# Rescheduled norm, routing and table steps, first-group down projection, and logits load in a hand-synchronised MoE kernel

A Trainium2 kernel in raw Bass, reviewed for correctness before it was run.

## The reference

~~~python
import numpy as np
import jax
import jax.numpy as jnp
def _softmax(x, axis=-1):
    return jax.nn.softmax(x, axis=axis)
def _gelu(x):
    return jax.nn.gelu(x, approximate=True)
def _silu(x):
    return jax.nn.silu(x)
def _sigmoid(x):
    return jax.nn.sigmoid(x)
def _layernorm(x, axis=-1, eps=1e-05):
    m = jnp.mean(x, axis=axis, keepdims=True)
    v = jnp.var(x, axis=axis, keepdims=True)
    return (x - m) / jnp.sqrt(v + eps)
def _scatter_add(tgt, idx, src, axis=0):
    return tgt.at[idx].add(src)
def _segment_sum(src, seg, n):
    return jax.ops.segment_sum(src, seg, n)
kernel_name = 'mk_cond_resid_d1_seqx_r8_198ce9'
def setup_inputs(seed: int=0):
    np.random.seed(seed)
    _w = jnp.asarray
    def _rec_inputs():
        import jax
        import jax.numpy as jnp
        _rk = jax.random.key(seed)
        x = 7.22e-05 + 1 * jax.random.normal(jax.random.fold_in(_rk, 1), (32, 128, 128), jnp.float32)
        _lenS = 128 - jax.random.randint(jax.random.fold_in(_rk, 7), (32,), 0, max(1, 128 // 4) + 1, jnp.int32)
        _lenS2 = 128 - jax.random.randint(jax.random.fold_in(_rk, 8), (32,), 0, max(1, 128 // 4) + 1, jnp.int32)
        cond_8 = -0.104238 + 1.01173 * jax.random.normal(jax.random.fold_in(_rk, 11), (32, 8), jnp.float32)
        return (x, cond_8)
    x, cond_8 = _rec_inputs()
    def _L0_cond_setup():
        import jax, jax.numpy as jnp
        import numpy as np
        TOP_K = 2
        NUM_MOE_LAYERS = 12
        def _gemma_mlp(x, gate_w, up_w, down_w):
            g = jnp.einsum('bsh,hi->bsi', x, gate_w)
            u = jnp.einsum('bsh,hi->bsi', x, up_w)
            return jnp.einsum('bsi,ih->bsh', jax.nn.gelu(g, approximate=True) * u, down_w)
        key = jax.random.key(seed)
        ks = jax.random.split(key, 8)
        B, S, H, I, E = (32, 32, 128, 512, 8)
        std = 0.02
        return {'x': jax.random.normal(ks[0], (B, S, H), jnp.float32), 'router_logits': jax.random.normal(ks[1], (B, E), jnp.float32), 'skill_gate': jax.random.normal(ks[2], (E, H, I), jnp.float32) * std, 'skill_up': jax.random.normal(ks[3], (E, H, I), jnp.float32) * std, 'skill_down': jax.random.normal(ks[4], (E, I, H), jnp.float32) * std, 'shared_gate': jax.random.normal(ks[5], (H, I), jnp.float32) * std, 'shared_up': jax.random.normal(ks[6], (H, I), jnp.float32) * std, 'shared_down': jax.random.normal(ks[7], (I, H), jnp.float32) * std}
    _L0_cond_all = _L0_cond_setup()
    _L0_cond_in = {k: v for k, v in _L0_cond_all.items() if k in ('skill_gate', 'skill_up', 'skill_down', 'shared_gate', 'shared_up', 'shared_down')}
    del _L0_cond_all
    return {'x': x, 'cond_8': cond_8, 'L0_cond_skill_gate': _L0_cond_in['skill_gate'], 'L0_cond_skill_up': _L0_cond_in['skill_up'], 'L0_cond_skill_down': _L0_cond_in['skill_down'], 'L0_cond_shared_gate': _L0_cond_in['shared_gate'], 'L0_cond_shared_up': _L0_cond_in['shared_up'], 'L0_cond_shared_down': _L0_cond_in['shared_down']}
def reference(x, cond_8, L0_cond_skill_gate, L0_cond_skill_up, L0_cond_skill_down, L0_cond_shared_gate, L0_cond_shared_up, L0_cond_shared_down):
    import jax
    import jax.numpy as jnp
    def _L0_cond_ref(x, router_logits, skill_gate, skill_up, skill_down, shared_gate, shared_up, shared_down):
        import jax, jax.numpy as jnp
        import numpy as np
        TOP_K = 2
        NUM_MOE_LAYERS = 12
        def _gemma_mlp(x, gate_w, up_w, down_w):
            g = jnp.einsum('bsh,hi->bsi', x, gate_w)
            u = jnp.einsum('bsh,hi->bsi', x, up_w)
            return jnp.einsum('bsi,ih->bsh', jax.nn.gelu(g, approximate=True) * u, down_w)
        B = x.shape[0]
        E = skill_gate.shape[0]
        rw = jax.nn.softmax(router_logits.astype(jnp.float32), axis=-1)
        w, sel = jax.lax.top_k(rw, TOP_K)
        w = w / w.sum(axis=-1, keepdims=True)
        w = w.astype(x.dtype)
        scale = 1.0 / NUM_MOE_LAYERS
        w = scale * w + (1.0 - scale) * jax.lax.stop_gradient(w)
        dense_w = jnp.zeros((B, E), x.dtype).at[jnp.arange(B)[:, None], sel].add(w)
        def step(acc, params):
            g, u, d, we = params
            return (acc + we[:, None, None] * _gemma_mlp(x, g, u, d), None)
        out, _ = jax.lax.scan(step, jnp.zeros_like(x), (skill_gate, skill_up, skill_down, dense_w.T))
        out = out + _gemma_mlp(x, shared_gate, shared_up, shared_down)
        return out
    x = x + _L0_cond_ref(x, cond_8, L0_cond_skill_gate, L0_cond_skill_up, L0_cond_skill_down, L0_cond_shared_gate, L0_cond_shared_up, L0_cond_shared_down)
    return x
_drawn_inputs = setup_inputs
def setup_inputs(seed=0):
    import zlib
    import numpy as np
    out = dict(_drawn_inputs(seed))
    spreads = {}
    factors = {'cond_8': 7.115,
     'L0_cond_skill_gate': 6.409,
     'L0_cond_skill_up': 6.323,
     'L0_cond_skill_down': 6.326,
     'L0_cond_shared_gate': 4.734,
     'L0_cond_shared_up': 4.652,
     'L0_cond_shared_down': 4.649}
    for name, (base, spread) in spreads.items():
        noise = np.random.default_rng([zlib.crc32(name.encode()), seed]).standard_normal(out[name].shape)
        drawn = base * np.exp(spread * noise) if base else spread * noise
        out[name] = jnp.asarray(drawn.astype(out[name].dtype))
    for name, factor in factors.items():
        out[name] = (out[name] * factor).astype(out[name].dtype)
    return out
~~~

## The kernel before

This version passed the check below.

~~~python
from contextlib import ExitStack
import concourse.bass as bass
from concourse import mybir
ALU = mybir.AluOpType
ACT = mybir.ActivationFunctionType
AX = mybir.AxisListType
F32 = mybir.dt.float32
F16 = mybir.dt.float16
BF16 = mybir.dt.bfloat16
I32 = mybir.dt.int32
U32 = mybir.dt.uint32
P = 128
TOP_K = 2
NUM_MOE_LAYERS = 12
EXP_MASK = 0x3F800000
SCALE_FIELD = 204
INV_FIELD = 254 - SCALE_FIELD
ONE_EXP = float(2 ** 23)
HIDDEN_SHIFT = float(2.0 ** -43)
NORM_FLOOR = float(2.0 ** -40)
ROW_FLOOR = NORM_FLOOR / P
def build(nc, xT, cond, skills, shared, outT):
    B, E = cond.shape
    H = xT.shape[0]
    S = xT.shape[1] // B
    W = shared.shape[1]
    I = W // 3
    C = I // P
    GR = 512 // S
    G = B // GR
    GN = GR * S
    assert H == P and S == P and I == GN and C == 4 and G == 8 and E == 8
    GATE, UP, DOWN = 0, 1, 2
    SH = G * C
    SK = B * TOP_K
    STEPS = SH + SK
    LAG = 6
    NH = LAG + 1
    N32 = 4
    XF, XA = 2, 5
    NG = 3
    ctx = ExitStack()
    with ctx:
        def sb(name, shape, dt):
            return ctx.enter_context(nc.sbuf_tensor(name, shape, dt))
        def ps(name, shape, dt=F32):
            return ctx.enter_context(nc.psum_tensor(name, shape, dt))
        def sem(name):
            return ctx.enter_context(nc.semaphore(name))
        xT32 = sb("xT32", [P, B * S], F32)
        x2 = sb("x2", [P, B, 2, S], F16)
        wsh32 = sb("wsh32", [P, W], F32)
        wsh = sb("wsh", [P, 3, 2, I], F16)
        wsk32 = sb("wsk32", [P, 3 * E * I], F32)
        wsk = sb("wsk", [P, 3 * 2 * E * I], F16)
        gel = sb("gel", [P, NG, GN], F32)
        h32 = sb("h32", [P, N32, GN], F32)
        h2 = sb("h2", [P, NH, C, 2, S], F16)
        zeros = sb("zeros", [P, GN], BF16)
        ones = sb("ones", [P, P], BF16)
        ident = sb("ident", [P, P], F32)
        parts = sb("parts", [P, E // 2], F32)
        floor = sb("floor", [P, 3 + XF], BF16)
        diag = sb("diag", [P, P], BF16)
        DC, GC, UC, XC, KC = 0, 1, 2, 3, 3 + G
        NS = 6 + G
        n_all = sb("n_all", [P, NS], F32)
        top = sb("top", [P, NS], F32)
        top2 = sb("top2", [P, NS], BF16)
        e_bits = sb("e_bits", [P, NS], U32)
        s_bits = sb("s_bits", [P, NS], I32)
        i_bits = sb("i_bits", [P, NS], I32)
        sc = s_bits[:, :].bitcast(F32)
        inv = i_bits[:, :].bitcast(F32)
        sh_gate = sb("sh_gate", [P, G], F32)
        sh_factor = sb("sh_factor", [P, G], F32)
        sh_inv = sb("sh_inv", [P, G], F32)
        sk_gate = sb("sk_gate", [P, G], F32)
        sk_factor = sb("sk_factor", [P, B, TOP_K], F32)
        sk_inv = sb("sk_inv", [P, G], F32)
        up_inv = sb("up_inv", [P, 1], F32)
        tmp_g = sb("tmp_g", [P, G], F32)
        tmp_k = sb("tmp_k", [P, 2, G], F32)
        logits = sb("logits", [B, E], F32)
        neg_max = sb("neg_max", [B, 1], F32)
        expv = sb("expv", [B, E], F32)
        expsum = sb("expsum", [B, 1], F32)
        rsum = sb("rsum", [B, 1], F32)
        probs = sb("probs", [B, E], F32)
        top_v = sb("top_v", [B, 8], F32)
        top_i = sb("top_i", [B, 8], U32)
        pair = sb("pair", [B, 1], F32)
        rpair = sb("rpair", [B, 1], F32)
        w_raw = sb("w_raw", [B, TOP_K], F32)
        w_live = sb("w_live", [B, TOP_K], F32)
        route = sb("route", [B, 2 * TOP_K], F32)
        warm = sb("warm", [B, 2], F32)
        ones32 = sb("ones32", [B, P], F32)
        spread = sb("spread", [B, B, 2 * TOP_K], F32)
        wexp = sb("wexp", [P, B, TOP_K], F32)
        PER_WORD = 2 * GR
        digit = sb("digit", [1, G, PER_WORD], F32)
        digits = sb("digits", [1, G, PER_WORD], F32)
        words_f = sb("words_f", [1, G], F32)
        words = sb("words", [1, G], I32)
        g_ps = [ps(f"g_ps{k}", [P, GN]) for k in range(2)]
        u_ps = [ps(f"u_ps{k}", [P, GN]) for k in range(2)]
        o_ps = [ps(f"o_ps{k}", [P, GN]) for k in range(2)]
        n_ps = [ps(f"n_ps{k}", [P, GN]) for k in range(2)]
        cond_in = sem("cond_in")
        x_in = [sem(f"x_in{n}") for n in range(4)]
        sh_in = [sem(f"sh_in{q}") for q in range(3)]
        sk_in = [sem(f"sk_in{q}") for q in range(3)]
        zeros_ok = sem("zeros_ok")
        zeroed = sem("zeroed")
        consts = sem("consts")
        r_negmax = sem("r_negmax")
        r_exp = sem("r_exp")
        r_step = sem("r_step")
        r_spread = sem("r_spread")
        r_routed = sem("r_routed")
        r_wexp = sem("r_wexp")
        r_words = sem("r_words")
        top_ok = sem("top_ok")
        part_ok = sem("part_ok")
        gram_ok = sem("gram_ok")
        diag_ok = sem("diag_ok")
        norm_ok = sem("norm_ok")
        n_red = sem("n_red")
        s_step = sem("s_step")
        scaled = sem("scaled")
        t_step = sem("t_step")
        tab_sh = sem("tab_sh")
        tab_sk = sem("tab_sk")
        x_hi_ok = sem("x_hi_ok")
        x_lo_ok = sem("x_lo_ok")
        sh_hi_ok = sem("sh_hi_ok")
        sh_lo_ok = sem("sh_lo_ok")
        sk_hi_ok = sem("sk_hi_ok")
        sk_lo_ok = sem("sk_lo_ok")
        g_ready = sem("g_ready")
        u_ready = sem("u_ready")
        gelu_ok = sem("gelu_ok")
        h_ok = sem("h_ok")
        hi_ok = sem("hi_ok")
        first_down = sem("first_down")
        lo_ok = sem("lo_ok")
        group_done = sem("group_done")
        row_done = sem("row_done")
        group_added = sem("group_added")
        row_added = sem("row_added")
        stored = sem("stored")
        FIRST, X_NEXT, K_GATE, X_REST, K_UP, K_DOWN = range(6)
        K_OF = (K_GATE, K_UP, K_DOWN)
        GRAMS = (K_GATE, K_UP)
        COLS = [(DC, XC + XF), (XC + XF, XC + XA), (KC, KC + 1), (XC + XA, XC + G), (KC + 1, KC + 2), (KC + 2, KC + 3)]
        def group(t):
            return t // C
        TOP_AT = {1: (2,), 3: (3, 4), 10: (5,), 11: (6, 7)}
        TOP_OF = {FIRST: 3 + XF, X_NEXT: 3 + XA, X_REST: 3 + G, K_DOWN: 4 + G}
        PART_AT = {14: 0, 16: 1, 18: 2, 20: 3}
        K_STEPS = [5, 10]
        MASK_AT = {3: X_NEXT, 9: K_GATE, 12: X_REST, 14: K_UP, 21: K_DOWN}
        SPREAD_AT = {4: X_NEXT, 10: K_GATE, 13: X_REST, 15: K_UP, 22: K_DOWN}
        ROUTE_AT = 6
        ROUTED_AT = 11
        TABLE_AT = {4: X_NEXT, 14: X_REST}
        SKILL_TABLES_AT = 24
        X_AT = {3: 0, 5: 2, 8: 3, 11: 4, 15: 5, 19: 6, 23: 7}
        X_NTH = {1: 1} | {j: n + 2 for n, j in enumerate(X_AT.values())}
        EG = 2
        PIECES = {12 + 2 * n: n for n in range(3 * E // EG)}
        def lag(t):
            return 3 if t < 12 else 4 if t < 18 else 5 if t < 24 else LAG
        def down_of(t):
            return t - lag(t)
        def x_part(j, part):
            return x2[:, j * GR:(j + 1) * GR, part, :]
        def x_full(j):
            return xT32[:, j * GN:(j + 1) * GN].rearrange("p (r s) -> p r s", r=GR)
        def piece_of(n):
            kind, g = divmod(n, E // EG)
            w = EG * I
            a = (kind * E // EG + g) * w
            hi, lo = ((2 * kind + part) * E * I + g * w for part in range(2))
            return kind, wsk32[:, a:a + w], wsk[:, hi:hi + w], wsk[:, lo:lo + w]
        wsk_bytes = wsk[:, :].bitcast(mybir.dt.uint8)
        def high_bits(ap):
            return ap.bitcast(BF16).rearrange("p (n two) -> p n two", two=2)[:, :, 1]
        def hidden_hi(t):
            return h2[:, t % NH, :, 0, :]
        def hidden_lo(t):
            return h2[:, t % NH, :, 1, :]
        def hidden_full(t):
            return h32[:, t % N32, :].rearrange("p (c s) -> p c s", c=C)
        block = ctx.enter_context(nc.Block())
        @block.sync
        def _(sp):
            for q in (GATE, UP, DOWN):
                sp.dma_start(wsh32[:, q * I:(q + 1) * I], shared[:, q * I:(q + 1) * I]).then_inc(sh_in[q], 16)
            for n, (a, b) in enumerate(((1, XF), (XF, XA), (XA, G))):
                sp.dma_start(xT32[:, a * GN:b * GN], xT[:, a * GN:b * GN]).then_inc(x_in[1 + n], 16)
            for q in (GATE, UP, DOWN):
                sp.dma_start(wsk32[:, q * E * I:(q + 1) * E * I], skills[:, q * E * I:(q + 1) * E * I]).then_inc(sk_in[q], 16)
            for j in range(G - 1):
                sp.wait_ge(row_added, GR * (j + 1))
                sp.dma_start(outT[:, j * GN:(j + 1) * GN], xT32[:, j * GN:(j + 1) * GN]).then_inc(stored, 16)
            for a, b in ((B - GR, B - 1), (B - 1, B)):
                sp.wait_ge(row_added, b)
                sp.dma_start(outT[:, a * S:b * S], xT32[:, a * S:b * S]).then_inc(stored, 16)
            sp.wait_ge(stored, 16 * (G + 1))
        @block.gpsimd
        def _(pool):
            nc.gpsimd.memset(zeros[:, :], 0.0).then_inc(zeros_ok, 1)
            nc.gpsimd.memset(ones32[:, :], 1.0).then_inc(consts, 1)
            nc.gpsimd.memset(ones[:, :], 1.0).then_inc(consts, 1)
            nc.gpsimd.memset(floor[:, :], ROW_FLOOR).then_inc(consts, 1)
            nc.gpsimd.memset(ident[:, :], 0.0).then_inc(zeroed, 1)
            pool.wait_ge(zeroed, 1)
            nc.gpsimd.affine_select(out=ident[:, :], in_=ident[:, :], compare_op=ALU.not_equal, fill=1.0, base=0,
                                    pattern=[[-1, P]], channel_multiplier=1).then_inc(consts, 1)
            for m in range(PER_WORD):
                last = nc.gpsimd.memset(digit[:, :, m], float(8 ** m))
            last.then_inc(consts, 1)
            def shared_tables(n):
                a, b = (0 if n == FIRST else COLS[n][0] - XC), COLS[n][1] - XC
                nth = (FIRST, X_NEXT, X_REST).index(n) + 1
                pool.wait_ge(scaled, n + 1)
                if n == FIRST:
                    nc.gpsimd.tensor_scalar(up_inv[:, :], inv[:, UC:UC + 1], 1.0 / HIDDEN_SHIFT, None, ALU.mult).then_inc(t_step, 1)
                nc.gpsimd.tensor_scalar(sh_factor[:, a:b], sc[:, XC + a:XC + b], HIDDEN_SHIFT, sc[:, GC:GC + 1], ALU.mult, ALU.mult)
                nc.gpsimd.tensor_scalar(sh_gate[:, a:b], inv[:, XC + a:XC + b], inv[:, GC:GC + 1], None, ALU.mult)
                pool.wait_ge(t_step, nth)
                nc.gpsimd.tensor_scalar(tmp_g[:, a:b], inv[:, XC + a:XC + b], up_inv[:, 0:1], inv[:, DC:DC + 1],
                                        ALU.mult, ALU.mult).then_inc(t_step, 1)
                pool.wait_ge(t_step, nth + 1)
                nc.gpsimd.tensor_tensor(sh_inv[:, a:b], tmp_g[:, a:b], sh_gate[:, a:b], ALU.mult).then_inc(tab_sh, 1)
            def skill_tables():
                ix, sx = inv[:, XC:XC + G], sc[:, XC:XC + G]
                pool.wait_ge(scaled, K_DOWN + 1)
                nc.gpsimd.tensor_scalar(tmp_k[:, 0, :], sx, HIDDEN_SHIFT, sc[:, KC:KC + 1], ALU.mult, ALU.mult)
                nc.gpsimd.tensor_scalar(tmp_k[:, 1, :], ix, inv[:, KC + 1:KC + 2], 1.0 / HIDDEN_SHIFT, ALU.mult, ALU.mult)
                nc.gpsimd.tensor_scalar(sk_gate[:, :], ix, inv[:, KC:KC + 1], inv[:, KC + 2:KC + 3], ALU.mult, ALU.mult).then_inc(t_step, 1)
                pool.wait_ge(t_step, 5)
                nc.gpsimd.tensor_tensor(sk_inv[:, :], tmp_k[:, 1, :], sk_gate[:, :], ALU.mult).then_inc(t_step, 1)
                pool.wait_ge(t_step, 6)
                nc.gpsimd.tensor_scalar(sk_gate[:, :], ix, inv[:, KC:KC + 1], None, ALU.mult)
                pool.wait_ge(r_wexp, 1)
                nc.gpsimd.tensor_tensor(sk_factor[:, :, :].rearrange("p (j r) k -> p j (r k)", r=GR),
                                        tmp_k[:, 0, :].unsqueeze(2).broadcast_to([P, G, GR * TOP_K]),
                                        wexp[:, :, :].rearrange("p (j r) k -> p j (r k)", r=GR), ALU.mult).then_inc(tab_sk, 1)
            shared_tables(FIRST)
            for t in range(C, STEPS):
                pool.wait_ge(hi_ok, t - C + 1)
                if t in X_AT:
                    pool.wait_ge(x_lo_ok, X_NTH[X_AT[t]])
                if t in PIECES:
                    pool.wait_ge(sk_lo_ok, PIECES[t] + 1)
                nc.gpsimd.tensor_tensor(hidden_lo(t), hidden_full(t), hidden_hi(t), ALU.subtract).then_inc(lo_ok, 1)
                if t in TABLE_AT:
                    shared_tables(TABLE_AT[t])
                if t == SKILL_TABLES_AT:
                    skill_tables()
        @block.scalar
        def _(act):
            act.dma_start(xT32[:, 0:GN], xT[:, 0:GN]).then_inc(x_in[0], 16)
            act.dma_start(logits[:, :], cond).then_inc(cond_in, 16)
            act.wait_ge(consts, 1)
            nc.scalar.activation(warm[:, 0:1], ones32[:, 0:1], ACT.Exp)
            act.wait_ge(r_negmax, 1)
            act.wait_ge(cond_in, 16)
            nc.scalar.activation(expv[:, :], logits[:, :], ACT.Exp, bias=neg_max[:, 0:1],
                                 accum_out=expsum[:, :]).then_inc(r_exp, 1)
            nc.scalar.activation(warm[:, 1:2], ones32[:, 0:1], ACT.Gelu_apprx_tanh)
            def shared_high(q):
                col = (GC, UC, DC)[q]
                nc.scalar.activation(wsh[:, q, 0, :], wsh32[:, q * I:(q + 1) * I], ACT.Copy,
                                     scale=sc[:, col:col + 1]).then_inc(sh_hi_ok, 1)
            def gelu(t):
                act.wait_ge(g_ready, t + 1)
                if t < C:
                    scale = 1.0
                elif t < SH:
                    scale = sh_gate[:, group(t):group(t) + 1]
                else:
                    scale = sk_gate[:, (t - SH) // 8:(t - SH) // 8 + 1]
                nc.scalar.activation(gel[:, t % NG, :], g_ps[t % 2][:, :], ACT.Gelu_apprx_tanh,
                                     scale=scale).then_inc(gelu_ok, 1)
            def cast(t):
                act.wait_ge(h_ok, t + 1)
                nc.scalar.copy(hidden_hi(t), hidden_full(t)).then_inc(hi_ok, 1)
            def x_high(j):
                act.wait_ge(scaled, (FIRST if j < XF else X_NEXT if j < XA else X_REST) + 1)
                nc.scalar.activation(x_part(j, 0), x_full(j), ACT.Copy, scale=sc[:, XC + j:XC + j + 1]).then_inc(x_hi_ok, 1)
            def skill_high(n):
                kind, w, hi, _ = piece_of(n)
                act.wait_ge(scaled, K_OF[kind] + 1)
                nc.scalar.activation(hi, w, ACT.Copy, scale=sc[:, KC + kind:KC + kind + 1]).then_inc(sk_hi_ok, 1)
            for t in range(STEPS):
                if t == C:
                    act.wait_ge(tab_sh, 1)
                if t == 2 * C:
                    act.wait_ge(tab_sh, 2)
                if t == XA * C:
                    act.wait_ge(tab_sh, 3)
                if t == SH:
                    act.wait_ge(tab_sk, 1)
                gelu(t)
                if t == 2:
                    act.wait_ge(scaled, FIRST + 1)
                    shared_high(GATE)
                    x_high(1)
                    shared_high(UP)
                if t == 3:
                    shared_high(DOWN)
                if t > C:
                    cast(t - 1)
                if t in X_AT:
                    x_high(X_AT[t])
                if t in PIECES:
                    skill_high(PIECES[t])
            cast(STEPS - 1)
        @block.vector
        def _(dve):
            def tops(col, src):
                nc.vector.tensor_reduce(top[:, col:col + 1], src, AX.X, ALU.max, apply_absolute_value=True).then_inc(top_ok, 1)
            def top_shared(q):
                dve.wait_ge(sh_in[q], 16)
                tops((GC, UC, DC)[q], wsh32[:, q * I:(q + 1) * I])
            def top_x(j):
                dve.wait_ge(x_in[0 if j == 0 else 1 if j < XF else 2 if j < XA else 3], 16)
                tops(XC + j, xT32[:, j * GN:(j + 1) * GN])
            def part_top(n):
                if n == 0:
                    dve.wait_ge(sk_in[DOWN], 16)
                nc.vector.tensor_reduce(parts[:, n:n + 1], wsk32[:, (2 * E + 2 * n) * I:(2 * E + 2 * n + 2) * I], AX.X, ALU.max,
                                        apply_absolute_value=True).then_inc(part_ok, 1)
            def mask(n):
                a, b = COLS[n]
                if n == K_DOWN:
                    dve.wait_ge(part_ok, E // 2)
                    tops(KC + DOWN, parts[:, :])
                if n not in GRAMS:
                    dve.wait_ge(top_ok, TOP_OF[n])
                    nc.vector.tensor_tensor(top2[:, a:b], top[:, a:b], top[:, a:b], ALU.mult).then_inc(diag_ok, 1)
                else:
                    kind = K_OF.index(n)
                    dve.wait_ge(gram_ok, kind + 1)
                    nc.vector.scalar_tensor_tensor(out=diag[:, :], in0=n_ps[0][:, 0:P], scalar=NORM_FLOOR,
                                                   in1=ident[:, :], op0=ALU.add, op1=ALU.mult).then_inc(diag_ok, 1)
            def scales(n):
                a, b = COLS[n]
                dve.wait_ge(norm_ok, n + 1)
                norm = n_ps[1][:, 0:b - a]
                if n in GRAMS:
                    norm = n_all[:, a:b]
                    nc.vector.tensor_reduce(norm, n_ps[1][:, 0:P], AX.X, ALU.max).then_inc(n_red, 1)
                    dve.wait_ge(n_red, K_OF.index(n) + 1)
                nc.vector.tensor_scalar(e_bits[:, a:b], norm.bitcast(U32), 1, EXP_MASK,
                                        ALU.logical_shift_right, ALU.bitwise_and).then_inc(s_step, 1)
                dve.wait_ge(s_step, n + 1)
                nc.vector.tensor_scalar(i_bits[:, a:b], e_bits[:, a:b], 1.0, INV_FIELD * ONE_EXP, ALU.mult, ALU.add)
                nc.vector.tensor_scalar(s_bits[:, a:b], e_bits[:, a:b], -1.0, SCALE_FIELD * ONE_EXP,
                                        ALU.mult, ALU.add).then_inc(scaled, 1)
                dve.wait_ge(scaled, n + 1)
            def x_low(j):
                dve.wait_ge(x_hi_ok, X_NTH[j])
                nc.vector.scalar_tensor_tensor(out=x_part(j, 1), in0=x_full(j), scalar=sc[:, XC + j:XC + j + 1],
                                               in1=x_part(j, 0), op0=ALU.mult, op1=ALU.subtract).then_inc(x_lo_ok, 1)
            def skill_low(n):
                kind, w, hi, lo = piece_of(n)
                dve.wait_ge(sk_hi_ok, n + 1)
                nc.vector.scalar_tensor_tensor(out=lo, in0=w, scalar=sc[:, KC + kind:KC + kind + 1], in1=hi,
                                               op0=ALU.mult, op1=ALU.subtract).then_inc(sk_lo_ok, 1)
            def shared_low(q, n):
                col = (GC, UC, DC)[q]
                dve.wait_ge(sh_hi_ok, n)
                nc.vector.scalar_tensor_tensor(out=wsh[:, q, 1, :], in0=wsh32[:, q * I:(q + 1) * I],
                                               scalar=sc[:, col:col + 1], in1=wsh[:, q, 0, :],
                                               op0=ALU.mult, op1=ALU.subtract).then_inc(sh_lo_ok, 1)
            def hidden(t):
                if t == C:
                    dve.wait_ge(tab_sh, 1)
                if t == XF * C:
                    dve.wait_ge(tab_sh, 2)
                if t == XA * C:
                    dve.wait_ge(tab_sh, 3)
                if t == SH:
                    dve.wait_ge(tab_sk, 1)
                dve.wait_ge(gelu_ok, t + 1)
                dve.wait_ge(u_ready, t + 1)
                if t < C:
                    nc.vector.tensor_tensor(h32[:, t % N32, :], gel[:, t % NG, :], u_ps[t % 2][:, :], ALU.mult).then_inc(h_ok, 1)
                    return
                if t - N32 < C:
                    dve.wait_ge(first_down, t - N32 + 1)
                else:
                    dve.wait_ge(lo_ok, t - N32 - C + 1)
                if t < SH:
                    factor = sh_factor[:, group(t):group(t) + 1]
                else:
                    b, k = divmod(t - SH, TOP_K)
                    factor = sk_factor[:, b, k:k + 1]
                nc.vector.scalar_tensor_tensor(out=h32[:, t % N32, :], in0=gel[:, t % NG, :], scalar=factor,
                                               in1=u_ps[t % 2][:, :], op0=ALU.mult, op1=ALU.mult).then_inc(h_ok, 1)
            def add_group(n):
                j = group(n * C)
                cols = xT32[:, j * GN:(j + 1) * GN]
                if n == 0:
                    dve.wait_ge(first_down, C)
                else:
                    dve.wait_ge(group_done, n)
                scale = 1.0 if n == 0 else sh_inv[:, j:j + 1]
                nc.vector.scalar_tensor_tensor(out=cols, in0=o_ps[n % 2][:, :], scalar=scale, in1=cols,
                                               op0=ALU.mult, op1=ALU.add).then_inc(group_added, 1)
            def add_row(b):
                cols = xT32[:, b * S:(b + 1) * S]
                dve.wait_ge(row_done, b + 1)
                dve.wait_ge(group_added, 1 + b // GR)
                nc.vector.scalar_tensor_tensor(out=cols, in0=o_ps[b % 2][:, 0:S], scalar=sk_inv[:, b // GR:b // GR + 1],
                                               in1=cols, op0=ALU.mult, op1=ALU.add).then_inc(row_added, 1)
            def probabilities():
                dve.wait_ge(r_exp, 1)
                nc.vector.reciprocal(rsum[:, :], expsum[:, :]).then_inc(r_step, 1)
                dve.wait_ge(r_step, 1)
                nc.vector.tensor_scalar(probs[:, :], expv[:, :], rsum[:, 0:1], None, ALU.mult).then_inc(r_step, 1)
                dve.wait_ge(r_step, 2)
                nc.vector.max(top_v[:, :], probs[:, :]).then_inc(r_step, 1)
                dve.wait_ge(r_step, 3)
                nc.vector.max_index(top_i[:, :], top_v[:, :], probs[:, :]).then_inc(r_step, 1)
                nc.vector.tensor_tensor(pair[:, :], top_v[:, 0:1], top_v[:, 1:2], ALU.add).then_inc(r_step, 1)
            def routing_weights():
                dve.wait_ge(r_step, 5)
                nc.vector.tensor_copy(route[:, TOP_K:], top_i[:, 0:TOP_K]).then_inc(r_step, 1)
                nc.vector.reciprocal(rpair[:, :], pair[:, :]).then_inc(r_step, 1)
                dve.wait_ge(r_step, 7)
                nc.vector.tensor_scalar(w_raw[:, :], top_v[:, 0:TOP_K], rpair[:, 0:1], None, ALU.mult).then_inc(r_step, 1)
                dve.wait_ge(r_step, 8)
                nc.vector.tensor_scalar(w_live[:, :], w_raw[:, :], 1.0 / NUM_MOE_LAYERS, None, ALU.mult).then_inc(r_step, 1)
                dve.wait_ge(r_step, 9)
                nc.vector.scalar_tensor_tensor(out=route[:, 0:TOP_K], in0=w_raw[:, :], scalar=1.0 - 1.0 / NUM_MOE_LAYERS,
                                               in1=w_live[:, :], op0=ALU.mult, op1=ALU.add).then_inc(r_step, 1)
            def routing_spread():
                dve.wait_ge(r_step, 10)
                for q in range(2 * TOP_K):
                    nc.vector.tensor_scalar(spread[:, :, q], ident[0:B, 0:B], route[:, q:q + 1], None, ALU.mult).then_inc(r_spread, 1)
            def routed_tables():
                routed = n_ps[1][:, P:P + 2 * TOP_K * B].rearrange("p (b q) -> p b q", b=B)
                dve.wait_ge(r_routed, 1)
                nc.vector.tensor_copy(wexp[:, :, :], routed[:, :, 0:TOP_K]).then_inc(r_wexp, 1)
                nc.vector.tensor_tensor(digits[:, :, :].rearrange("p j (r k) -> p (j r) k", k=TOP_K), routed[0:1, :, TOP_K:],
                                        digit[:, :, :].rearrange("p j (r k) -> p (j r) k", k=TOP_K), ALU.mult).then_inc(r_words, 1)
                dve.wait_ge(r_words, 1)
                nc.vector.tensor_reduce(words_f[:, :], digits[:, :, :], AX.X, ALU.add).then_inc(r_words, 1)
                dve.wait_ge(r_words, 2)
                nc.vector.tensor_copy(words[:, :], words_f[:, :]).then_inc(r_words, 1)
            dve.wait_ge(cond_in, 16)
            nc.vector.tensor_reduce(neg_max[:, :], logits[:, :], AX.X, ALU.max, negate=True).then_inc(r_negmax, 1)
            dve.wait_ge(consts, 5)
            probabilities()
            for q in (GATE, UP, DOWN):
                top_shared(q)
            top_x(0)
            top_x(1)
            mask(FIRST)
            for t in range(STEPS):
                hidden(t)
                if t - 1 in X_AT:
                    x_low(X_AT[t - 1])
                if t - 1 in PIECES:
                    skill_low(PIECES[t - 1])
                if t == 0:
                    scales(FIRST)
                if t in PART_AT:
                    part_top(PART_AT[t])
                if t in TOP_AT:
                    for j in TOP_AT[t]:
                        top_x(j)
                if t == 2:
                    shared_low(GATE, 1)
                    x_low(1)
                    shared_low(UP, 2)
                if t == C:
                    shared_low(DOWN, 3)
                if t in SPREAD_AT:
                    scales(SPREAD_AT[t])
                if t in MASK_AT:
                    mask(MASK_AT[t])
                if t == C - 1:
                    routing_weights()
                    routing_spread()
                if t == ROUTED_AT:
                    routed_tables()
                if t == 7:
                    add_group(0)
                n, c = divmod(down_of(t - 1), C)
                if c == C - 1 and 1 <= n < G and down_of(t - 1) != down_of(t - 2):
                    add_group(n)
                b, k = divmod(t - SH - LAG - 1, TOP_K)
                if k == TOP_K - 1 and b >= 0:
                    add_row(b)
            for b in range((STEPS - SH - LAG - 1) // TOP_K, B):
                add_row(b)
        @block.tensor
        def _(pe):
            def keep_warm(n):
                for _ in range(n):
                    nc.tensor.matmul(g_ps[1][:, :], zeros[:, 0:P], zeros[:, :], start=True, stop=True)
            def gram(out, src, start):
                n = src.shape[1] // P
                for i in range(n):
                    block_ap = high_bits(src[:, i * P:(i + 1) * P])
                    last = nc.tensor.matmul(out, block_ap, block_ap, start=(start and i == 0), stop=(i == n - 1),
                                            skip_group_check=True)
                return last
            def spread_norms(n):
                a, b = COLS[n]
                pe.wait_ge(diag_ok, n + 1)
                if n not in GRAMS:
                    sums = n_ps[1][:, 0:b - a]
                    nc.tensor.matmul(sums, ones[:, :], floor[:, 0:b - a], start=True, stop=False)
                    nc.tensor.matmul(sums, ones[:, :], top2[:, a:b], start=False, stop=True).then_inc(norm_ok, 1)
                else:
                    nc.tensor.matmul(n_ps[1][:, 0:P], ones[:, :], diag[:, :], start=True, stop=True).then_inc(norm_ok, 1)
            def gate_up_first(c, q):
                out = (g_ps, u_ps)[q][c % 2][:, :]
                if c >= 2:
                    pe.wait_ge(gelu_ok if q == GATE else h_ok, c - 1)
                nc.tensor.matmul(out, wsh32[:, q * I + c * P:q * I + (c + 1) * P], xT32[:, 0:GN],
                                 start=True, stop=True).then_inc((g_ready, u_ready)[q], 1)
            def down_first(c):
                pe.wait_ge(h_ok, c + 1)
                nc.tensor.matmul(o_ps[0][:, :], wsh32[:, DOWN * I + c * P:DOWN * I + (c + 1) * P],
                                 h32[:, c % N32, :], start=(c == 0), stop=(c == C - 1)).then_inc(first_down, 1)
            def half_shared(t, q):
                j, c = group(t), t % C
                xh, xl = x_part(j, 0), x_part(j, 1)
                out = (g_ps, u_ps)[q][t % 2][:, :].rearrange("p (r s) -> p r s", r=GR)
                w_hi, w_lo = (wsh[:, q, part, c * P:(c + 1) * P] for part in range(2))
                pe.wait_ge(gelu_ok if q == GATE else h_ok, t - 1)
                if t == C:
                    pe.wait_ge(sh_lo_ok, q + 1)
                if c == 0 and q == GATE:
                    pe.wait_ge(x_lo_ok, X_NTH[j])
                nc.tensor.matmul(out, w_hi, xh, start=True, stop=False)
                nc.tensor.matmul(out, w_hi, xl, start=False, stop=False)
                nc.tensor.matmul(out, w_lo, xh, start=False, stop=True).then_inc((g_ready, u_ready)[q], 1)
            def down_shared(t):
                n, c = divmod(t, C)
                out = o_ps[n % 2][:, :].rearrange("p (r s) -> p r s", r=GR)
                w_hi, w_lo = (wsh[:, DOWN, part, c * P:(c + 1) * P] for part in range(2))
                if t == C:
                    pe.wait_ge(sh_lo_ok, DOWN + 1)
                if c == 0 and n >= 2:
                    pe.wait_ge(group_added, n - 1)
                pe.wait_ge(lo_ok, t - C + 1)
                nc.tensor.matmul(out, w_hi, hidden_hi(t), start=(c == 0), stop=False)
                nc.tensor.matmul(out, w_hi, hidden_lo(t), start=False, stop=False)
                last = nc.tensor.matmul(out, w_lo, hidden_hi(t), start=False, stop=(c == C - 1))
                if c == C - 1:
                    last.then_inc(group_done, 1)
            def weights(at, kind, part, c):
                return wsk_bytes[:, bass.ds(at + 2 * ((2 * kind + part) * E * I + c * P), 2 * P)].bitcast(F16)
            def half_skill(t, kind, at):
                b = (t - SH) // TOP_K
                xh, xl = x2[:, b, 0, :], x2[:, b, 1, :]
                w_hi, w_lo = ([weights(at, kind, part, c) for c in range(C)] for part in range(2))
                for ap in w_hi + w_lo:
                    pe.lower_ap(ap, for_matmul_weights=True)
                pe.wait_ge(gelu_ok if kind == GATE else h_ok, t - 1)
                for c in range(C):
                    cols = (g_ps, u_ps)[kind][t % 2][:, c * S:(c + 1) * S]
                    nc.tensor.matmul(cols, w_hi[c], xh, start=True, stop=False)
                    nc.tensor.matmul(cols, w_hi[c], xl, start=False, stop=False)
                    last = nc.tensor.matmul(cols, w_lo[c], xh, start=False, stop=True)
                last.then_inc((g_ready, u_ready)[kind], 1)
            def down_skill(t, at):
                b, k = divmod(t - SH, TOP_K)
                out = o_ps[b % 2][:, 0:S]
                w_hi, w_lo = ([weights(at, DOWN, part, c) for c in range(C)] for part in range(2))
                for ap in w_hi + w_lo:
                    pe.lower_ap(ap, for_matmul_weights=True)
                if k == 0 and b >= 2:
                    pe.wait_ge(row_added, b - 1)
                if k == 0 and b < 2:
                    pe.wait_ge(group_added, G - 1 + b)
                pe.wait_ge(lo_ok, t - C + 1)
                for c in range(C):
                    hi, lo = h2[:, t % NH, c, 0, :], h2[:, t % NH, c, 1, :]
                    nc.tensor.matmul(out, w_hi[c], hi, start=(k == 0 and c == 0), stop=False)
                    nc.tensor.matmul(out, w_hi[c], lo, start=False, stop=False)
                    last = nc.tensor.matmul(out, w_lo[c], hi, start=False, stop=(k == TOP_K - 1 and c == C - 1))
                if k == TOP_K - 1:
                    last.then_inc(row_done, 1)
            pe.wait_ge(zeros_ok, 1)
            keep_warm(8)
            pe.wait_ge(x_in[0], 16)
            pe.wait_ge(sh_in[GATE], 16)
            gate_up_first(0, GATE)
            pe.wait_ge(sh_in[UP], 16)
            gate_up_first(0, UP)
            gate_up_first(1, GATE)
            gate_up_first(1, UP)
            pe.wait_ge(consts, 3)
            spread_norms(FIRST)
            gate_up_first(2, GATE)
            gate_up_first(2, UP)
            pe.wait_ge(sh_in[DOWN], 16)
            down_first(0)
            for t in range(2, SH):
                if t >= C:
                    half_shared(t, GATE)
                    if down_of(t) >= C and down_of(t) != down_of(t - 1):
                        down_shared(down_of(t))
                    if t in SPREAD_AT:
                        spread_norms(SPREAD_AT[t])
                    half_shared(t, UP)
                elif t == C - 1:
                    gate_up_first(t, GATE)
                    gate_up_first(t, UP)
                    down_first(1)
                    down_first(2)
                if t == C - 1:
                    down_first(C - 1)
                for kind in range(2):
                    n = t - K_STEPS[kind]
                    if 0 <= n < 4:
                        if n == 0:
                            pe.wait_ge(sk_in[kind], 16)
                        if n == 0 and kind:
                            pe.wait_ge(diag_ok, K_OF[kind - 1] + 1)
                        a = (kind * E + 2 * n) * I
                        for half in range(2):
                            last = gram(n_ps[0][:, 0:P], wsk32[:, a + half * I:a + (half + 1) * I],
                                        n == 0 and half == 0)
                        if n == 3:
                            last.then_inc(gram_ok, 1)
                if t == ROUTE_AT:
                    pe.wait_ge(r_spread, 2 * TOP_K)
                    pe.wait_ge(s_step, X_NEXT + 1)
                    nc.tensor.matmul(n_ps[1][:, P:P + 2 * TOP_K * B], ones32[:, :], spread[:, :, :].rearrange("p b q -> p (b q)"),
                                     start=True, stop=True).then_inc(r_routed, 1)
            pe.wait_ge(r_words, 3)
            _, word = nc.values_load_multi_w_load_instructions(
                words[0:1, :], engines=[pe.engine], min_val=0, max_val=8 ** PER_WORD - 1,
                skip_runtime_bounds_check_because="eight numbers of 0 to E - 1, three bits each")
            def shifted(t):
                n, m = divmod(t - SH, PER_WORD)
                s = word[n] >> (3 * m)
                pe.lower_val(s)
                return s
            def masked(s):
                e = s & (E - 1)
                pe.lower_val(e)
                return e
            def offset(e):
                a = e * (2 * I)
                pe.lower_val(a)
                return a
            at = {SH: offset(masked(shifted(SH)))}
            for t in range(SH, STEPS):
                if t == SH:
                    pe.wait_ge(sk_lo_ok, 2 * E // EG)
                    pe.wait_ge(x_lo_ok, G)
                more = t + 1 < STEPS
                if more:
                    ahead = shifted(t + 1)
                half_skill(t, GATE, at[t])
                if more:
                    ahead = masked(ahead)
                if more:
                    at[t + 1] = offset(ahead)
                if t - LAG < SH:
                    down_shared(t - LAG)
                else:
                    if t - LAG == SH:
                        pe.wait_ge(sk_lo_ok, 3 * E // EG)
                    down_skill(t - LAG, at[t - LAG])
                half_skill(t, UP, at[t])
            for t in range(STEPS - LAG, STEPS):
                down_skill(t, at[t])
def kernel(x, cond_8, L0_cond_skill_gate, L0_cond_skill_up, L0_cond_skill_down, L0_cond_shared_gate,
           L0_cond_shared_up, L0_cond_shared_down):
    import numpy as np
    import concourse.bacc as bacc
    from concourse.bass_utils import run_bass_kernel_spmd
    x, cond = np.asarray(x), np.ascontiguousarray(cond_8)
    sg, su, sd = np.asarray(L0_cond_skill_gate), np.asarray(L0_cond_skill_up), np.asarray(L0_cond_skill_down)
    hg, hu, hd = np.asarray(L0_cond_shared_gate), np.asarray(L0_cond_shared_up), np.asarray(L0_cond_shared_down)
    B, S, H = x.shape
    E, _, I = sg.shape
    C = I // 128
    xT = np.ascontiguousarray(x.transpose(2, 0, 1).reshape(H, B * S))
    skills = np.ascontiguousarray(np.concatenate(
        [sg.transpose(1, 0, 2).reshape(128, -1), su.transpose(1, 0, 2).reshape(128, -1),
         sd.reshape(E, C, 128, H).transpose(2, 0, 1, 3).reshape(128, -1)], axis=1))
    shared = np.ascontiguousarray(np.concatenate([hg, hu, hd.reshape(C, 128, H).transpose(1, 0, 2).reshape(128, C * H)], axis=1))
    arrays = {"xT": xT, "cond": cond, "skills": skills, "shared": shared}
    nc = bacc.Bacc("TRN2", target_bir_lowering=False, num_devices=1)
    aps = {n: nc.dram_tensor(n, a.shape, mybir.dt.from_np(a.dtype), kind="ExternalInput").ap() for n, a in arrays.items()}
    outT = nc.dram_tensor("outT", xT.shape, F32, kind="ExternalOutput").ap()
    build(nc, aps["xT"], aps["cond"], aps["skills"], aps["shared"], outT)
    got = run_bass_kernel_spmd(nc, [arrays], core_ids=[0]).results[0]["outT"]
    return np.ascontiguousarray(got.reshape(H, B, S).transpose(1, 2, 0))
~~~

## The change

The change evens out the load on each pipeline step of the shared-expert phase. Column maxima, skill norms, scale computation and table building move to later or emptier steps, and the routing tables are taken one step earlier. The remaining float32 down projections of the first group are spread over steps 3, 4 and 5 of the tensor engine. The small logits load moves to the head of the SP queue, so that the ACT queue issues only the first x tile.

~~~diff
--- before.py
+++ after.py
@@ -155,18 +155,18 @@
         GRAMS = (K_GATE, K_UP)
         COLS = [(DC, XC + XF), (XC + XF, XC + XA), (KC, KC + 1), (XC + XA, XC + G), (KC + 1, KC + 2), (KC + 2, KC + 3)]
         def group(t):
             return t // C
-        TOP_AT = {1: (2,), 3: (3, 4), 10: (5,), 11: (6, 7)}
+        TOP_AT = {1: (2,), 3: (3, 4), 10: (5,), 11: (6,), 12: (7,)}
         TOP_OF = {FIRST: 3 + XF, X_NEXT: 3 + XA, X_REST: 3 + G, K_DOWN: 4 + G}
-        PART_AT = {14: 0, 16: 1, 18: 2, 20: 3}
+        PART_AT = {16: 0, 18: 1, 20: 2, 22: 3}
         K_STEPS = [5, 10]
-        MASK_AT = {3: X_NEXT, 9: K_GATE, 12: X_REST, 14: K_UP, 21: K_DOWN}
-        SPREAD_AT = {4: X_NEXT, 10: K_GATE, 13: X_REST, 15: K_UP, 22: K_DOWN}
+        MASK_AT = {3: X_NEXT, 9: K_GATE, 12: X_REST, 14: K_UP, 23: K_DOWN}
+        SPREAD_AT = {4: X_NEXT, 11: K_GATE, 14: X_REST, 16: K_UP, 26: K_DOWN}
         ROUTE_AT = 6
-        ROUTED_AT = 11
-        TABLE_AT = {4: X_NEXT, 14: X_REST}
-        SKILL_TABLES_AT = 24
+        ROUTED_AT = 10
+        TABLE_AT = {4: X_NEXT, 15: X_REST}
+        SKILL_TABLES_AT = 27
         X_AT = {3: 0, 5: 2, 8: 3, 11: 4, 15: 5, 19: 6, 23: 7}
         X_NTH = {1: 1} | {j: n + 2 for n, j in enumerate(X_AT.values())}
         EG = 2
         PIECES = {12 + 2 * n: n for n in range(3 * E // EG)}
@@ -195,8 +195,9 @@
             return h32[:, t % N32, :].rearrange("p (c s) -> p c s", c=C)
         block = ctx.enter_context(nc.Block())
         @block.sync
         def _(sp):
+            sp.dma_start(logits[:, :], cond).then_inc(cond_in, 16)
             for q in (GATE, UP, DOWN):
                 sp.dma_start(wsh32[:, q * I:(q + 1) * I], shared[:, q * I:(q + 1) * I]).then_inc(sh_in[q], 16)
             for n, (a, b) in enumerate(((1, XF), (XF, XA), (XA, G))):
                 sp.dma_start(xT32[:, a * GN:b * GN], xT[:, a * GN:b * GN]).then_inc(x_in[1 + n], 16)
@@ -263,9 +264,8 @@
                     skill_tables()
         @block.scalar
         def _(act):
             act.dma_start(xT32[:, 0:GN], xT[:, 0:GN]).then_inc(x_in[0], 16)
-            act.dma_start(logits[:, :], cond).then_inc(cond_in, 16)
             act.wait_ge(consts, 1)
             nc.scalar.activation(warm[:, 0:1], ones32[:, 0:1], ACT.Exp)
             act.wait_ge(r_negmax, 1)
             act.wait_ge(cond_in, 16)
@@ -611,18 +611,17 @@
                 if t >= C:
                     half_shared(t, GATE)
                     if down_of(t) >= C and down_of(t) != down_of(t - 1):
                         down_shared(down_of(t))
+                    if t - C < 2:
+                        down_first(t - 2)
                     if t in SPREAD_AT:
                         spread_norms(SPREAD_AT[t])
                     half_shared(t, UP)
                 elif t == C - 1:
                     gate_up_first(t, GATE)
                     gate_up_first(t, UP)
                     down_first(1)
-                    down_first(2)
-                if t == C - 1:
-                    down_first(C - 1)
                 for kind in range(2):
                     n = t - K_STEPS[kind]
                     if 0 <= n < 4:
                         if n == 0:
~~~

## The check

The check is the build for the chip, then a run in the instruction-level simulator with its race detector on. The run must end, and the outputs must be finite and agree with the reference within bounds. The ways it can end:

A. it passes
B. a data race: two accesses to the same memory (SBUF, PSUM or DRAM) that nothing orders, a PSUM bank conflict among them
C. a semaphore race: a wait that different increments can meet, or an increment or clear that is not ordered with a wait and can change what the wait sees
D. deadlock or hang: instructions wait on each other for ever, whether the build finds the cycle, the simulator stops, or the run times out
E. NaN or inf turns up in an output or on the way
F. wrong values: finite, but they differ from the reference by more than the check allows
G. a read of memory that was never written or still holds another tile's data, or an access out of bounds
H. the build refuses the kernel: no space, an operand or instruction that the hardware rules do not allow, or a check of the builder such as low-precision accumulation
I. the chip stops the program with an error

## The review, before the run

**Logits DMA.** `cond_in` still receives exactly 16, and ACT and DVE both still wait for 16 before reading `logits`. Safe.

**`down_first`.** Chunk 1 runs at PE step 3, chunk 2 at step 4 and chunk 3 at step 5, all in `o_ps[0]`.
- `start` stays on c=0 and `stop` on c=3, and no other matmul enters that bank in between. `down_shared(4)` at step 7 uses `o_ps[1]`, and `down_shared(8)` waits for `group_added` 1.
- `hidden(4..7)` waits for `first_down` 1..4. PE supplies these before the loop and at steps 3, 4 and 5.
- `down_first(3)` needs `h_ok` 4, which is `hidden(3)`. There is no cycle.

**Counters.**
- `top_ok` reaches 5, 8 and 11 before `FIRST`, `X_NEXT` and `X_REST`. `top_x(7)` at step 12 precedes `mask(X_REST)` in the same trip. `K_DOWN` needs 12, and `part_ok` is 4 after step 22, before the mask at 23.
- `diag_ok` rises before the loop and at DVE steps 3, 9, 12, 14, 23. `norm_ok` rises before the loop and at PE steps 4, 11, 14, 16, 26. `scaled` rises at DVE steps 0, 4, 11, 14, 16, 26. All keep the enum order.
- `t_step` still runs 1 to 6.
- `skill_high` needs `scaled` 3 at ACT step 12, 5 at step 20 and 6 at step 28. These come from DVE steps 11, 16 and 26.
- `x_high(5)` at ACT step 15 needs `scaled` 4 from DVE step 14. `tab_sh` 3 is wanted at step 20 and Pool builds it at 15. `tab_sk` is wanted at 32 and built at 27. No deadlock found.

**`diag`.** `mask(K_UP)` at DVE step 14 overwrites it after `scales(K_GATE)` waited for `norm_ok` 3. Safe.

**`n_ps[0]`.** The second gram waits for `diag_ok` 3. Safe.

**`n_ps[1]`.** One 2 KiB bank holds the norm sums in columns 0:128 and the routed values in 128:256. PE writes both parts and DVE reads both.
- The route matmul at PE step 6 is guarded by `pe.wait_ge(s_step, X_NEXT + 1)`. The columns are disjoint, so this wait protects the bank.
- `X_REST` at PE step 14 waits for `diag_ok` 4 from DVE step 12, after `scales(K_GATE)` at step 11. Safe.
- `K_UP` at PE step 16 waits for `diag_ok` 5. It is raised at DVE step 14 after `scales(X_REST)`, because the spread branch precedes the mask branch. `K_DOWN` is similar. Safe.
- `K_GATE` is the doubtful one. `routed_tables()` now runs at DVE step 10 and reads `n_ps[1][:, P:P + 2 * TOP_K * B]`. PE runs `spread_norms(K_GATE)` at step 11, writing `n_ps[1][:, 0:P]`.

Its own wait is `diag_ok` 3, raised by `mask(K_GATE)` at DVE step 9, before the routed reads. Among the other PE waits up to that point are `h_ok` 9, `gelu_ok` 10, `lo_ok` 5 and `group_added` 1. None follows the step-10 routed reads. The wait on `r_words` 3 comes only after the shared loop.

In the other direction, DVE first waits for `norm_ok` 3 at step 11, after the routed reads. So the pair is unordered both ways.

Before the change, routed reads at step 11 followed `scales(K_GATE)` at step 10, and the next PE write waited for DVE step 12. Swapping the two steps removed the first ordering.

The timing is close as well. After `UP(10)`, DVE does `hidden(10)` and `top_x(5)` before the reads, while PE does eight gram matmuls, `GATE(11)` and `down_shared(8)` before the write.

The Trainium skill's PSUM page says that a TensorE write and a VectorE read in one bank and quadrant collide even on disjoint columns. Here all four quadrants are shared.

**Numerics.** The scale arithmetic is unchanged. `start=True` clears written bits, not the routed data, so the values would survive in a simulator.

The place deserving least trust is `ROUTED_AT = 10` against `K_GATE: 11`.

Chances: A 14, B 77, C 2, D 3, E 0.5, F 1.5, G 0.5, H 1, I 0.5.

Forecast: B

## The result

The version failed with a data race.

~~~text
PsumBankConflict: PSUM bank conflict (core 0): PE WRITE(n_ps1) and the earlier DVE READ(n_ps1) both use PSUM bank 7, partitions 0-31, and nothing orders them: the earlier instruction is DVE instruction #54 and engine PE is only synchronized with DVE instructions through #50. Two engines may not access one 2048-byte PSUM bank within the same 32-partition quadrant at the same time, reads included and whether or not their bytes overlap (here partitions 0-0 on DVE and 0-127 on PE): the bank is one single-ported RAM per partition and the hardware does not arbitrate. On trn2 the NEFF runs to completion and NRT reports TRAINIUM_NC_ERROR_TYPE_PSUM_COLLISION (NRT_EXEC_COMPLETED_WITH_ERR, code 1004), a colliding read can return corrupted data and a colliding Activation or DVE write is mostly dropped; measured for every pairing of a PE write, an Activation read or write and a DVE read or write in one block, clean across quadrants and across banks. Order the two with a semaphore wait, or put them on different banks. (neuron-cc's scheduler fences such pairs, in a pass concourse does not run; Tile serializes the accesses to each PSUM bank.)
Prior Instruction I-891 : DVE TensorTensor out=[dt.float32@digits_set:[[64, 1], [1, 64]]] in=[dt.float32@n_ps1_set+130:[[512, 1], [4, 32], [1, 2]], dt.float32@digit_set:[[64, 1], [1, 64]]] op=AluOpType.mult  update:S[r_words]++1
Current Instruction I-1600 :  PE Matmult wait:S[diag_ok]>=3 out=[dt.float32@n_ps1_set:[[512, 128], [1, 128]]] in=[dt.bfloat16@diag_set:[[128, 128], [1, 128]], dt.bfloat16@ones_set:[[128, 128], [1, 128]]] start_tensor_calc=True stop_tensor_calc=True tile_size=(128, 128) tile_position=(0, 0)  update:S[norm_ok]++1
~~~

## The repair

A later version passed the same check. Against the failing version:

~~~diff
--- before.py
+++ after.py
@@ -163,7 +163,7 @@
         MASK_AT = {3: X_NEXT, 9: K_GATE, 12: X_REST, 14: K_UP, 23: K_DOWN}
         SPREAD_AT = {4: X_NEXT, 11: K_GATE, 14: X_REST, 16: K_UP, 26: K_DOWN}
         ROUTE_AT = 6
-        ROUTED_AT = 10
+        ROUTED_AT = 11
         TABLE_AT = {4: X_NEXT, 15: X_REST}
         SKILL_TABLES_AT = 27
         X_AT = {3: 0, 5: 2, 8: 3, 11: 4, 15: 5, 19: 6, 23: 7}
~~~

## Why

**The fault.** Two lines of the change act together: `ROUTED_AT = 10` and `11: K_GATE` in `SPREAD_AT`. `n_ps[1]` is one bank. The eight PSUM tensors fill banks 0 to 7 in order, so this one is bank 7, as the message says. Norm sums use its first 128 columns and the routed values use columns 128 to 255.

At DVE step 10, `routed_tables()` reads the routed values twice: the copy into `wexp`, then the multiply into `digits`. At PE step 11, `spread_norms(K_GATE)` writes `n_ps[1][:, 0:P]` behind `pe.wait_ge(diag_ok, n + 1)`, which is `diag_ok` 3. That increment comes from `mask(K_GATE)` at DVE step 9, before both reads.

The message's numbers fit this. After `mask(K_GATE)`, DVE issues `hidden(10)`, `top_x(5)`, the `wexp` copy and the `digits` multiply, with nothing else between them. If the mask is #50, the multiply is #54. The message says PE is synchronized with DVE "through #50" and names #54 as the reader. The reported read starts at offset 130, which is `P + TOP_K`, and the reported write carries `wait:S[diag_ok]>=3`.

No other PE wait up to that point is later than the mask. Among them are `h_ok` 9, `gelu_ok` 10, `lo_ok` 5 and `group_added` 1. `pe.wait_ge(r_words, 3)` stands after the shared loop. The other direction is open too: DVE waits for `norm_ok` 3 only in `scales(K_GATE)` at step 11, after the reads.

Before the change, `scales(K_GATE)` ran at DVE step 10 and the routed reads at step 11. The reads therefore followed the K_GATE write through `norm_ok` 3. The next PE write, X_REST, waited for `diag_ok` 4 from DVE step 12, which is after the reads. No wait was written to keep the routed reads apart from the norm writes; the step numbers, through waits that serve other purposes, supplied both orders.

**The repair.** One line, `ROUTED_AT = 11`, keeps `K_GATE` at 11. In the DVE loop the branch `if t in SPREAD_AT` stands before `if t == ROUTED_AT`. So in trip 11, `scales(K_GATE)` waits for `norm_ok` 3 first, and the PE write is complete before the routed reads begin. The next PE write into the bank, X_REST at PE step 14, waits for `diag_ok` 4 from `mask(X_REST)` at DVE step 12, after the reads. Both directions are ordered by existing semaphores, so the line cures the fault and does not merely silence the report.

**What is unrelated.** The repaired version passed with the rest of the change in place. The logits load on the SP queue, the spreading of `down_first`, the moved column maxima and partial maxima, and the later skill and shared tables are not to blame.

**What the evidence does not settle.** The message names only the `digits` read. By the code the `wexp` copy just before it has the same gap, on all partitions. No run shows whether the values would have been right without the detector.

## On a chip

Yes, it could do harm. The Trainium skill's PSUM page says that a TensorE write and a VectorE read in one bank and quadrant collide even on disjoint columns, that the run ends with status 1004, and that the colliding read mostly gets wrong data; here that data is the routing weights and the expert numbers. Whether the two would overlap in time on a chip was not run.

## The review in hindsight

The review was right, and named both the pair and the letter. The deciding step was to treat `n_ps[1]` as one bank, despite the disjoint columns, and to ask of each PE write which DVE instruction its wait really covers: "Its own wait is `diag_ok` 3, raised by `mask(K_GATE)` at DVE step 9, before the routed reads." It then listed other late PE waits with their values, found the reverse direction open as well from the place of the `norm_ok` 3 wait, and compared with the old step numbers.

The review also says under numerics that "the values would survive in a simulator". The argument for the race does not rest on it.

## What to carry to other kernels

When steps in a hand-synchronised schedule are renumbered, list every access to each shared PSUM bank again and name the wait that separates each neighbouring pair on different engines. An order may rest only on two step numbers and the order of branches within a trip, so moving either step by one can remove it. Disjoint columns do not help: a TensorE write and a VectorE read in the same bank and quadrant need an ordering wait. A wait covers what the signalling engine had finished, or had itself waited for, by that increment; it does not cover what that engine runs afterwards.
